# A change to a kernel

A Trainium2 kernel in raw Bass. Each change is traced through the code before it is run; then its result is given, and at the end why.

## The inputs

The reference program's inputs, by name, type and shape:

~~~text
L0_attn_x: float32 [4, 1024, 256]
L0_attn_in_proj_w: float32 [2176, 256]
L0_attn_conv_w: float32 [1024, 1, 4]
L0_attn_conv_b: float32 [1024]
L0_attn_A_param: float32 [16, 64, 64]
L0_attn_ln_w: float32 [1024]
L0_attn_ln_b: float32 [1024]
L0_attn_out_proj_w: float32 [256, 1024]
L0_ffn_router_weight: float32 [16, 256]
L0_ffn_e_bias: float32 [16]
L0_ffn_gate_w: float32 [16, 128, 256]
L0_ffn_up_w: float32 [16, 128, 256]
L0_ffn_down_w: float32 [16, 256, 128]
L0_ffn_sh_gate_w: float32 [256, 256]
L0_ffn_sh_up_w: float32 [256, 256]
L0_ffn_sh_down_w: float32 [256, 256]
~~~

## The kernel

This version passes the check below. Parts that the changes do not touch are left out, as marked.

~~~python
from contextlib import ExitStack
import concourse.bass as bass
from concourse import mybir
P = 128
D = 256
KT = D // P
TOK = 4096
TILE = 512
# ... lines 9 to 15 stand in the diff
RING = 4
LAG = 2
AHEAD = 4
# ... lines 19 to 21 left out
LN_EPS = 1e-5
DI = 1024
CT = DI // P
NST = 64
HALF = P // 2
TAPS = 4
# ... lines 28 to 30 left out
NCOL = 2 * DI + 2 * P
# ... lines 32 to 40 left out
    for par in range(2):
        body(par, par)
    with eng.Fori(1, NT // 2) as i:
        for par in range(2):
            body(i * 2 + par, par)
def ffn_block(nc, ctx, whole, consts, label, src, dst, gate_rows, w):
    ident = consts["ident"]
    def sb(name, shape, dt=F32):
        return ctx.enter_context(nc.sbuf_tensor(f"{label}_{name}", shape, dt))
# ... lines 50 to 56 left out
    wgu_hi = sb("wgu_hi", [P, NU, KT, 2, P], F32R)
    wgu_lo = sb("wgu_lo", [P, NU, KT, 2, P], F32R)
    wd_hi = sb("wd_hi", [P, NU, D], F32R)
    wd_lo = sb("wd_lo", [P, NU, D], F32R)
# ... lines 61 to 63 left out
    raw = sb("raw", [P, 4, 3 * D])
# ... lines 65 to 68 left out
    x_res = sb("x_res", [P, SUB, D])
# ... lines 70 to 96 left out
    gate_b = sb("gate_b", [P, RING, TILE])
    sg = sb("sg", [P, 2, TILE])
# ... lines 99 to 103 left out
    small_in = sem("small_in")
    w_hi_ready = sem("w_hi_ready")
    w_lo_ready = sem("w_lo_ready")
    init_done = sem("init_done")
    x_in = sem("x_in")
    res_in = sem("res_in")
    ln_read = sem("ln_read")
    var_ready = sem("var_ready")
    rstd_ready = sem("rstd_ready")
# ... lines 113 to 123 left out
    gate_in = [sem(f"gate_in{i}") for i in range(RING)]
    gu_ready = sem("gu_ready")
    silu_done = sem("silu_done")
    gated = sem("gated")
# ... lines 128 to 132 left out
    out_in_psum = sem("out_in_psum")
# ... lines 134 to 147 left out
    def _(sp):
# ... lines 149 to 152 left out
        def load_weights(n):
            if n >= 4:
                sp.wait_ge(w_lo_ready, 1 + n - 3)
            sp.dma_start(raw[:, n % 4, 0:2 * D], w["gate_up"][:, n, :]).then_inc(raw_in[n % 4], 16)
            sp.dma_start(raw[:, n % 4, 2 * D:3 * D], w["down"][:, n, :]).then_inc(raw_in[n % 4], 16)
# ... lines 158 to 167 left out
        def store_rows(t, par):
            if not isinstance(t, int):
                settle(sp)
            after(sp, gated, E * (t - 1))
            sp.wait_ge(combT_ready, t + 1)
            sp.dma_start(rows_v[par], combT[:]).then_inc(rows_out, 16)
# ... lines 174 to 184 left out
        def store(t):
# ... lines 186 to 188 left out
            sp.dma_start(to, x_res[:]).then_inc(stored, 16)
        def load_res(t):
            settle(sp)
# ... lines 192 to 207 stand in the diff
                    load_res(t)
            store_rows(t + 1, 1 - par)
# ... lines 210 to 215 left out
    def _(pool):
# ... lines 217 to 226 left out
        def split_low(n):
            pool.wait_ge(w_hi_ready, 1 + 2 * (n + 1))
            nc.gpsimd.tensor_tensor(wgu_lo[:, n].rearrange("p k g i -> p (k g i)"), raw[:, n % 4, 0:2 * D],
                                    wgu_hi[:, n].rearrange("p k g i -> p (k g i)").bitcast(F32), ALU.subtract)
            nc.gpsimd.tensor_tensor(wd_lo[:, n, :], raw[:, n % 4, 2 * D:3 * D], wd_hi[:, n, :].bitcast(F32),
                                    ALU.subtract).then_inc(w_lo_ready, 1)
        for n in range(AHEAD):
# ... lines 234 to 246 stand in the diff
    @block.scalar
    def _(act):
        act.wait_ge(small_in, 32)
        nc.scalar.copy(wr_hi[:], wr_raw[:]).then_inc(w_hi_ready, 1)
# ... lines 251 to 256 left out
        def copy_rows(t):
            act.wait_ge(comb_in_psum, t + 1)
            after(act, rows_out, 16 * t)
            nc.scalar.copy(combT[:], tr_ps[:, 0, 0:P]).then_inc(combT_ready, 1)
# ... lines 261 to 264 left out
        def split_high(n):
            act.wait_ge(raw_in[n % 4], 32 * (n // 4 + 1))
            nc.scalar.copy(wgu_hi[:, n].rearrange("p k g i -> p (k g i)"), raw[:, n % 4, 0:2 * D]).then_inc(w_hi_ready, 1)
            nc.scalar.copy(wd_hi[:, n, :], raw[:, n % 4, 2 * D:3 * D]).then_inc(w_hi_ready, 1)
# ... lines 269 to 279 stand in the diff
                act.wait_ge(gu_ready, NU * t + n + 1)
                nc.scalar.activation(sg[:, n % 2, :], gu_ps[:, n % 2, 0, :], ACT.Silu).then_inc(silu_done, 1)
                if n >= 1:
                    round_h(t, n - 1)
                elif not first:
                    round_h(t - 1, NU - 1)
                if n == 1 and not first:
# ... lines 287 to 292 stand in the diff
                    squash(t + 1)
                if n == 16:
# ... lines 295 to 299 left out
    def _(dve):
        links = [0]
        def link(ins):
            links[0] += 1
            ins.then_inc(chain, 1)
            dve.wait_ge(chain, links[0])
# ... lines 306 to 311 stand in the diff
        nc.vector.memset(h[:, 0, 0:1], 0.0).then_inc(h_ready, 1)
        nc.vector.memset(h[:, 1, 0:1], 0.0).then_inc(h_ready, 1)
# ... lines 314 to 318 left out
        def statistics(t):
            new_chain()
            dve.wait_ge(x_in, 16 * (t + 1))
            for s in range(SUB):
                link(nc.vector.bn_stats(bn[:, s, :], x_ln[:, s, :]))
            for s in range(SUB):
                link(nc.vector.bn_aggr(mv[:, s, :], bn[:, s, :]))
            nc.vector.tensor_scalar(var[:], mv[:, :, 1], LN_EPS, None, ALU.add).then_inc(var_ready, 1)
# ... lines 327 to 372 left out
        def route_weights():
# ... lines 374 to 379 left out
            link(nc.vector.tensor_scalar(trec[:], trec[:], 2.5, None, ALU.mult))
# ... lines 381 to 388 stand in the diff
                                    ALU.mult).then_inc(h_ready, 1)
        def rest_of_h(t, n):
            dve.wait_ge(h_hi_ready, NU * t + n + 1)
# ... lines 392 to 406 left out
        def tile(t, par):
            first = isinstance(t, int) and t == 0
            for n in range(NU):
                gate(t, n)
                if n >= 1:
# ... lines 412 to 417 stand in the diff
                    add_residual(t - 1)
# ... lines 419 to 434 left out
    def _(pe):
        def product(out, w_hi, w_lo, x_hi, x_lo, start, stop):
            nc.tensor.matmul(out, w_hi, x_hi, start=start, stop=False)
            nc.tensor.matmul(out, w_hi, x_lo, start=False, stop=False)
            return nc.tensor.matmul(out, w_lo, x_hi, start=False, stop=stop)
        def transpose_xn(t):
            pe.wait_ge(xn_ready, SUB * (t + 1))
            after(pe, out_ready, t - 1)
            for k in range(KT):
                for s in range(SUB):
                    last = nc.tensor.transpose(tr_ps[:, k, s * P:(s + 1) * P], xn[:, s, k * P:(k + 1) * P], ident[:])
            last.then_inc(xT_in_psum, 1)
# ... lines 447 to 457 left out
        def transpose_comb(t):
            pe.wait_ge(comb_ready, t + 1)
            nc.tensor.transpose(tr_ps[:, 0, 0:P], comb[:].rearrange("p s e -> p (s e)"), ident[:]).then_inc(comb_in_psum, 1)
# ... lines 461 to 477 left out
        def transpose_out(t):
            pe.wait_ge(oT_ready, t + 1)
            for s in range(SUB):
                for k in range(KT):
                    col = s * D + k * P
                    last = nc.tensor.transpose(tr_ps[:, col // TILE, col % TILE:col % TILE + P],
                                               oT[:, k, s * P:(s + 1) * P], ident[:])
            last.then_inc(out_in_psum, 1)
        def tile(t, par):
# ... lines 487 to 492 stand in the diff
                    down(t - 1, NU - LAG + n)
                if n == 2 and not first:
# ... lines 495 to 504 left out
        transpose_xn(0)
# ... lines 506 to 512 stand in the diff
        transpose_out(NT - 1)
def attn_block(nc, ctx, whole, consts, label, src, dst, scratch, w):
    ident = consts["ident"]
    def sb(name, shape, dt=F32):
        return ctx.enter_context(nc.sbuf_tensor(f"{label}_{name}", shape, dt))
# ... lines 518 to 521 left out
    mm_ps = psum("mm_ps", [P, 2, TILE])
    xu_ps = psum("xu_ps", [P, 2, TILE])
    zy_ps = psum("zy_ps", [P, 2, TILE])
    y_ps = psum("y_ps", [P, 2, TILE])
# ... lines 526 to 533 stand in the diff
    rate = sb("rate", [P, 1])
# ... lines 535 to 538 left out
    ones = sb("ones", [P, P])
    flag_f = sb("flag_f", [P, 2])
    flag = sb("flag", [P, 1], I32)
# ... lines 542 to 552 left out
    g1_hi = sb("g1_hi", [P, 2, TILE], F32R)
    g1_lo = sb("g1_lo", [P, 2, TILE], F32R)
    g23_hi = sb("g23_hi", [P, 2, TILE], F32R)
    g23_lo = sb("g23_lo", [P, 2, TILE], F32R)
# ... lines 557 to 561 left out
    raw = sb("raw", [P, 2, TAPS - 1 + TILE])
# ... lines 563 to 570 left out
    yn = sb("yn", [P, DI])
    ybn = sb("ybn", [P, 2, 6])
    ymv = sb("ymv", [P, 2])
    yvar = sb("yvar", [P, 1])
    yrstd = sb("yrstd", [P, 1])
    ynT_hi = sb("ynT_hi", [P, CT, P], F32R)
    ynT_lo = sb("ynT_lo", [P, CT, P], F32R)
    x_res = sb("x_res", [P, SUB, D])
    ga = sb("ga", [P, PAIRS])
    gs = sb("gs", [P, PAIRS])
# ... lines 581 to 591 stand in the diff
    def after(eng, name, count):
        if not isinstance(count, int) or count > 0:
            eng.wait_ge(s[name], count)
    def settle(eng):
# ... lines 596 to 606 stand in the diff
    def _(sp):
        def load_x(t):
            if isinstance(t, int):
                if t:
                    sp.wait_ge(s["ln_read"], t)
                sp.dma_start(x_ln[:], src_v[:, t * SUB:(t + 1) * SUB, :]).then_inc(s["x_in"], 16)
            else:
                at = sp.snap((t % NT) * SUB)
# ... lines 615 to 623 stand in the diff
        for i, name in enumerate(("conv_b", "ln_w", "ln_b")):
            sp.dma_start(vecs[:, i, :], w[name]).then_inc(s["small_in"], 16)
        sp.dma_start(ga[:], w["A_pairs"]).then_inc(s["ga_in"], 16)
# ... lines 627 to 635 stand in the diff
            if isinstance(t, int):
# ... lines 637 to 689 left out
    def _(pool):
        links = [0]
        def link(ins):
            links[0] += 1
            ins.then_inc(s["pchain"], 1)
            pool.wait_ge(s["pchain"], links[0])
# ... lines 696 to 698 left out
        G = nc.gpsimd
# ... lines 700 to 719 left out
        make(G.affine_select(out=causal[:], in_=causal[:], compare_op=ALU.is_ge, fill=0, base=0, pattern=[[1, P]],
                             channel_multiplier=-1))
        make(G.affine_select(out=pick[:, 0:1], in_=ones[:, 0:1], compare_op=ALU.is_ge, fill=0.0, base=HALF - 1,
                             pattern=[[0, 1]], channel_multiplier=-1))
        make(G.affine_select(out=pick[:, 1:2], in_=ones[:, 0:1], compare_op=ALU.is_ge, fill=0.0, base=-HALF,
                             pattern=[[0, 1]], channel_multiplier=1))
# ... lines 726 to 748 stand in the diff
            before = raw[:, j % 2, 0:TAPS - 1]
            end = raw[:, j % 2, TILE:TILE + TAPS - 1]
            if par == 0:
                link(G.tensor_tensor(carry[:, j, :], end, zeros[:], ALU.add))
                link(G.memset(before, 0.0))
# ... lines 754 to 788 stand in the diff
                                    ALU.add).then_inc(s["res_biased"], 1)
                with pool.If(general == 0):
                    pool.wait_ge(s["S_hi_ready"], c + 1)
                    G.tensor_tensor(S_lo[:], S[:], S_hi[:].bitcast(F32), ALU.subtract).then_inc(s["S_lo_ready"], 1)
# ... lines 793 to 796 left out
                if q == 3:
                    rest_of_m(t + 1, nx)
# ... lines 799 to 807 stand in the diff
    @block.scalar
    def _(act):
        A = nc.scalar
# ... lines 811 to 820 left out
        act.wait_ge(s["init_a"], 5)
        A.activation(ga[:], ga[:], ACT.Exp, scale=-1.0).then_inc(s["init_a"], 1)
        act.wait_ge(s["a_in"], 32)
# ... lines 824 to 834 stand in the diff
        def copy_bc(t, par, i):
# ... lines 836 to 838 left out
        def round_g(t, par):
            act.wait_ge(s["g_ready"], 3 * (t + 1))
            A.copy(g1_hi[:, par, :], g[:, 0, :]).then_inc(s["g_hi_ready"], 1)
            A.copy(g23_hi[:, 0, :], g[:, 1, :]).then_inc(s["g_hi_ready"], 1)
            A.copy(g23_hi[0:HALF, 1, :], g[0:HALF, 2, :]).then_inc(s["g_hi_ready"], 1)
        def round_bo(t, par):
            act.wait_ge(s["bo_in_psum"], t + 1)
            A.copy(bo_hi[:, par].rearrange("p q t -> p (q t)"), mm_ps[:, 0, :]).then_inc(s["bo_hi_ready"], 1)
        def round_m(t, par):
            act.wait_ge(s["m_masked"], t + 1)
            A.copy(m_hi[:, par], m_full[:]).then_inc(s["m_hi_ready"], 1)
# ... lines 850 to 856 left out
        def round_ynT(c):
            act.wait_ge(s["yn_in_psum"], c + 1)
            after(act, "out_in_psum", c)
            A.copy(ynT_hi[:].rearrange("p c t -> p (c t)"), zy_ps[:].rearrange("p b t -> p (b t)")).then_inc(s["ynT_hi_ready"], 1)
# ... lines 861 to 864 left out
        def silu_z(c):
            act.wait_ge(s["z_in_psum"], c + 1)
            after(act, "y_gated", c)
            A.activation(sz[:], zy_ps[:].rearrange("p b t -> p (b t)"), ACT.Silu).then_inc(s["z_ready"], 1)
        round_xT(0, 0)
        for i in range(2):
# ... lines 871 to 884 stand in the diff
        copy_xp(1, 0)
        copy_xp(1, 1)
        act.wait_ge(s["flag_ready"], 1)
        general = act.value_load(flag[0:1, 0:1], min_val=0, max_val=1)
        def tile(t, par):
# ... lines 890 to 895 stand in the diff
                    act.wait_ge(s["y_in_psum"], c + 1)
                    act.wait_ge(s["S_ready"], c + 1)
                    A.copy(S_hi[:], S[:]).then_inc(s["S_hi_ready"], 1)
# ... lines 899 to 906 stand in the diff
                        act.wait_ge(s["gbc_out"], 16 * (t + 1))
                        copy_bc(t + 1, nx, 0)
# ... lines 909 to 930 left out
    def _(dve):
        V = nc.vector
        links = [0]
        def link(ins):
            links[0] += 1
            ins.then_inc(s["chain"], 1)
            dve.wait_ge(s["chain"], links[0])
# ... lines 938 to 947 left out
            V.tensor_scalar(var[:], mv[:, :, 1], LN_EPS, None, ALU.add).then_inc(s["var_ready"], 1)
# ... lines 949 to 959 left out
        def rest_of_bo(t, par):
            dve.wait_ge(s["bo_hi_ready"], t + 1)
            V.tensor_tensor(bo_lo[:, par].rearrange("p q t -> p (q t)"), mm_ps[:, 0, :],
                            bo_hi[:, par].rearrange("p q t -> p (q t)").bitcast(F32), ALU.subtract).then_inc(s["bo_lo_ready"], 1)
        def mask_m(t, par):
            settle(dve)
            dve.wait_ge(s["m_in_psum"], t + 1)
            after(dve, "m_lo_ready", t)
            V.copy_predicated(m_full[:], causal[:].unsqueeze(1).broadcast_to([P, SUB, P]),
# ... lines 969 to 977 stand in the diff
                    link(ins)
            ins.then_inc(s["conv_done"], 1)
        def rest_of_ynT(c):
            dve.wait_ge(s["ynT_hi_ready"], c + 1)
            V.tensor_tensor(ynT_lo[:].rearrange("p c t -> p (c t)"), zy_ps[:].rearrange("p b t -> p (b t)"),
                            ynT_hi[:].rearrange("p c t -> p (c t)").bitcast(F32), ALU.subtract).then_inc(s["ynT_lo_ready"], 1)
# ... lines 984 to 990 stand in the diff
                             sz[:, 0:NST].unsqueeze(1).broadcast_to([P, CT, NST]), ALU.not_equal))
        link(V.tensor_reduce(flag_f[:, 0:1], S[:, 0:CT * NST], AX.X, ALU.max))
        dve.wait_ge(s["init_a"], 7)
        link(V.tensor_scalar(sz[:, NST:2 * NST], sz[:, NST:2 * NST], MAX_RATE, None, ALU.is_gt))
# ... lines 995 to 1018 stand in the diff
        def rest_of_X(c):
            dve.wait_ge(s["X_hi_ready"], c + 1)
            V.tensor_tensor(X_lo[:], xu_ps[:].rearrange("p b t -> p (b t)"), X_hi[:].bitcast(F32),
                            ALU.subtract).then_inc(s["X_lo_ready"], 1)
        rest_of_X(0)
        def tile(t, par):
            nx = 1 - par
            for q in range(SUB):
# ... lines 1027 to 1032 stand in the diff
                    link(V.tensor_copy(gb[0:HALF, :], gbc[0:HALF, 0, :]))
                    link(V.tensor_copy(gb[HALF:P, :], gbc[HALF:P, 1, :]))
# ... lines 1035 to 1058 left out
                        V.tensor_copy(S[:], u).then_inc(s["S_ready"], 1)
# ... lines 1060 to 1065 left out
                new_chain()
                dve.wait_ge(s["y_in_psum"], c + 1)
# ... lines 1068 to 1097 stand in the diff
    @block.tensor
    def _(pe):
        def product(out, w_hi, w_lo, x_hi, x_lo, start, stop):
            nc.tensor.matmul(out, w_hi, x_hi, start=start, stop=False)
            nc.tensor.matmul(out, w_hi, x_lo, start=False, stop=False)
            return nc.tensor.matmul(out, w_lo, x_hi, start=False, stop=stop)
        def transpose_xn(t):
            pe.wait_ge(s["xn_ready"], SUB * (t + 1))
            after(pe, "raw_ready", CT * t)
            for k in range(KT):
                for i in range(SUB):
                    last = nc.tensor.transpose(mm_ps[:, k, i * P:(i + 1) * P], xn[:, i, k * P:(k + 1) * P], ident[:])
            last.then_inc(s["xT_in_psum"], 1)
# ... lines 1111 to 1115 left out
        def project_bc(t, par):
            for i, col in enumerate((COL_BC, COL_CB)):
                if isinstance(t, int) and t == 0:
                    pe.wait_ge(s["xT_lo_ready"], 1)
                else:
                    pe.wait_ge(s["raw_ready"], CT * t + i + 1)
                project(mm_ps[:, i, :], col, par).then_inc(s["bc_in_psum"], 1)
        def project_x(t, par, j, before, count):
# ... lines 1124 to 1130 stand in the diff
            last.then_inc(s["bo_in_psum"], 1)
            for q in range(SUB):
                a = q * P
                for blk in range(2):
# ... lines 1135 to 1137 left out
                    last = product(mm_ps[:, 1, t0:t0 + HALF], b_hi, b_lo, g23_hi[0:HALF, 0, t0:t0 + HALF],
                                   g23_lo[0:HALF, 0, t0:t0 + HALF], True, True)
            last.then_inc(s["m_in_psum"], 1)
        def transpose_yn(c):
            pe.wait_ge(s["z_ready"], c + 2)
            pe.wait_ge(s["yn_ready"], c + 1)
            for j in range(CT):
                last = nc.tensor.transpose(zy_ps[:, j // SUB, (j % SUB) * P:(j % SUB + 1) * P], yn[:, j * P:(j + 1) * P], ident[:])
            last.then_inc(s["yn_in_psum"], 1)
        def project_out(c, left):
# ... lines 1148 to 1155 stand in the diff
                after(pe, "ynT_lo_ready", c - 1)
            col = COL_Z + n * TILE
            for k in range(KT):
                xh, xl = xT_hi[:, par, k, q * P:(q + 1) * P], xT_lo[:, par, k, q * P:(q + 1) * P]
                last = product(zy_ps[:, n, :], xh, xl, win_hi[:, k, col:col + TILE], win_lo[:, k, col:col + TILE],
# ... lines 1161 to 1163 left out
        def transpose_x(t, c, par, q):
# ... lines 1165 to 1168 left out
            else:
                pe.wait_ge(s["out_added"], c - 1)
            for j in range(CT):
                last = nc.tensor.transpose(xu_ps[:, j // SUB, (j % SUB) * P:(j % SUB + 1) * P],
# ... lines 1173 to 1205 stand in the diff
            for q in range(SUB):
# ... lines 1207 to 1212 stand in the diff
                with pe.Else():
                    if q == 0:
                        pe.wait_ge(s["bo_lo_ready"], t + 1)
                    for n in range(2):
                        cols = slice(n * TILE, (n + 1) * TILE)
                        last = product(xu_ps[:, n, :], bo_hi[:, par, q, :], bo_lo[:, par, q, :], X_hi[:, cols], X_lo[:, cols],
# ... lines 1219 to 1230 left out
                with pe.Else():
# ... lines 1232 to 1235 left out
                    for n in range(2):
                        cols = slice(n * TILE, (n + 1) * TILE)
                        last = product(y_ps[:, n, :], m_hi[:, par, q, :], m_lo[:, par, q, :], X_hi[:, cols], X_lo[:, cols],
                                       True, first)
                        if not first:
                            ca = slice(q * P, (q + 1) * P)
# ... lines 1242 to 1249 stand in the diff
                if q == 1:
                    project_x(t + 1, nx, 4, "raw_ready", CT * (t + 1) + 3)
# ... lines 1252 to 1273 left out
def program(nc, x, in_proj, out_proj, conv_w, conv_b, ln_w, ln_b, A, A_pairs, gate_up, down, router, e_bias, out):
# ... lines 1275 to 1280 left out
    with ExitStack() as whole:
        ident = whole.enter_context(nc.sbuf_tensor("ident", [P, P], F32))
# ... lines 1283 to 1295 left out
def kernel(**inputs):
# ... lines 1297 to 1300 left out
    def channels(name):
        a = i[name].reshape(CT, P, -1).transpose(1, 0, 2)
        return a if a.shape[2] > 1 else a[:, :, 0]
# ... lines 1304 to 1313 stand in the diff
        out_proj=i[attn + "out_proj_w"].reshape(D, CT, P).transpose(2, 1, 0),
        conv_w=channels(attn + "conv_w"),
# ... lines 1316 to 1318 left out
        A=i[attn + "A_param"].reshape(DI, NST),
        A_pairs=i[attn + "A_param"].reshape(PAIRS, P).T,
        gate_up=np.stack([gate, up], 1).reshape(NU, 2, P, KT, P).transpose(4, 0, 3, 1, 2).reshape(P, NU, 2 * D),
        down=down.transpose(2, 0, 1),
# ... lines 1323 to 1334 left out
~~~

## The check

Each version is built for the chip and then run in the instruction-level simulator with its race detector on. The run must end, and the outputs must be finite and agree with the reference within bounds. A version can fail by a data race, a semaphore race, a deadlock, NaN or inf, wrong values, a read of memory that it has not written, or a refusal by the build. The simulator fills memory that was never written with NaN and refuses most reads of bytes that still belong to an earlier tile. The race detector takes semaphore waits and drains, with what follows from them, as order. Queue order serves between TensorE's matmuls and transposes, except in the row-tile case below; on another engine it does not order a compute instruction's write after an earlier compute instruction's read, whatever the distance. It also counts as data races, when nothing orders them, two engines on one PSUM bank and 32-partition quadrant, reads included; two matmuls from different row tiles of one tiling mode into one bank and quadrant; and two Pool instructions in which different Q7 cores both read or both write the same 16 partitions, the cores being counted from each operand's start partition. A wait on an engine's compute instruction covers its earlier compute instructions. Most reads of SBUF or PSUM bytes last written under another tensor's name are refused, padding included.

## Change 1, to the kernel above

~~~diff
--- before.py
+++ after.py
@@ -9,7 +9,8 @@
 SUB = TILE // P
 NT = TOK // TILE
 E = 16
-NU = E + 2
+SH = 2
+NU = SH + E
 GROUPS = 4
 EPG = E // GROUPS
 HS = 3
@@ -192,16 +193,19 @@
             of = tile_of(src_v, t)
             after(sp, stored, 16 * t)
             sp.dma_start(x_res[:], of).then_inc(res_in, 16)
-        for n in range(4):
+        for n in range(AHEAD):
             load_weights(n)
-        store_rows(0, 0)
         def tile(t, par):
+            if isinstance(t, int) and t == 0:
+                for n in range(SH):
+                    load_weights(n + AHEAD)
+                store_rows(0, 0)
             for n in range(E):
                 if n == 0:
                     load_x(t + 1)
                 load_gate(t, par, n)
-                if isinstance(t, int) and t == 0 and n + 4 < NU:
-                    load_weights(n + 4)
+                if isinstance(t, int) and t == 0 and SH + n + AHEAD < NU:
+                    load_weights(SH + n + AHEAD)
                 if n == STORE_AT and not (isinstance(t, int) and t == 0):
                     store(t - 1)
                 if n == STORE_AT + 3:
@@ -234,13 +238,12 @@
             split_low(n)
         def tile(t, par):
             for n in range(NU):
-                if n < E:
+                if n >= SH:
+                    e = n - SH
                     pool.wait_ge(silu_done, NU * t + n + 1)
-                    pool.wait_ge(gate_in[n % RING], 16 * (E // RING * t + n // RING + 1))
-                    nc.gpsimd.tensor_tensor(sg[:, n % 2, :], sg[:, n % 2, :], gate_b[:, n % RING, :],
+                    pool.wait_ge(gate_in[e % RING], 16 * (E // RING * t + e // RING + 1))
+                    nc.gpsimd.tensor_tensor(sg[:, n % 2, :], sg[:, n % 2, :], gate_b[:, e % RING, :],
                                             ALU.mult).then_inc(gated, 1)
-                if isinstance(t, int) and t == 0 and n + AHEAD < NU:
-                    split_low(n + AHEAD)
                 if n == 2:
                     rstd_of(t + 1)
         pairs_of_tiles(pool, tile)
@@ -269,11 +272,12 @@
         def take_sum(t):
             act.wait_ge(down_done, NU * (t + 1) + HS)
             nc.scalar.mul(oT[:], acc_ps[:], 0.5).then_inc(oT_ready, 1)
+        split_high(0)
+        split_high(1)
         round_xT(0, 0)
         squash(0)
-        for n in range(AHEAD):
+        for n in range(2, AHEAD):
             split_high(n)
-        copy_rows(0)
         def tile(t, par):
             first = isinstance(t, int) and t == 0
             for n in range(NU):
@@ -287,6 +291,8 @@
                     take_sum(t - 1)
                 if first and n + AHEAD < NU:
                     split_high(n + AHEAD)
+                if first and n == 1:
+                    copy_rows(0)
                 if n == 7:
                     round_xT(t + 1, 1 - par)
                 if n == 9:
@@ -306,6 +312,13 @@
         def new_chain():
             dve.sem_clear(chain)
             links[0] = 0
+        def split_low(n):
+            dve.wait_ge(w_hi_ready, 1 + 2 * (n + 1))
+            dve.wait_ge(w_lo_ready, 1 + n)
+            nc.vector.tensor_tensor(wgu_lo[:, n].rearrange("p k g i -> p (k g i)"), raw[:, n % 4, 0:2 * D],
+                                    wgu_hi[:, n].rearrange("p k g i -> p (k g i)").bitcast(F32), ALU.subtract)
+            nc.vector.tensor_tensor(wd_lo[:, n, :], raw[:, n % 4, 2 * D:3 * D], wd_hi[:, n, :].bitcast(F32),
+                                    ALU.subtract).then_inc(w_lo_ready, 1)
         for g in range(GROUPS):
             link(nc.vector.memset(later[:, g:g + 1], float(GROUPS - 1 - g)))
         link(nc.vector.memset(seek[:], SENTINEL))
@@ -381,8 +394,8 @@
             nc.vector.tensor_tensor(comb[:, :, 0:E], picked[:], trec[:].unsqueeze(2).broadcast_to([P, SUB, E]),
                                     ALU.mult).then_inc(comb_ready, 1)
         def gate(t, n):
-            if n < E:
-                dve.wait_ge(gated, E * t + n + 1)
+            if n >= SH:
+                dve.wait_ge(gated, E * t + n - SH + 1)
             else:
                 dve.wait_ge(silu_done, NU * t + n + 1)
             nc.vector.tensor_tensor(h[:, n % HS, :], gu_ps[:, n % 2, 1, :], sg[:, n % 2, :],
@@ -412,6 +425,8 @@
                     rest_of_h(t, n - 1)
                 elif not first:
                     rest_of_h(t - 1, NU - 1)
+                if first and n + AHEAD < NU:
+                    split_low(n + AHEAD)
                 if n == 1:
                     statistics(t + 1)
                 if n == 3 and not first:
@@ -487,6 +502,8 @@
             first = isinstance(t, int) and t == 0
             for n in range(NU):
                 gate_up(t, par, n)
+                if first and n == 1:
+                    transpose_comb(0)
                 if n >= LAG:
                     down(t, n - LAG)
                 elif not first:
@@ -506,7 +523,6 @@
         pe.wait_ge(w_lo_ready, 1)
         router(0, 0)
         transpose_scores(0)
-        transpose_comb(0)
         pairs_of_tiles(pe, tile)
         for n in range(NU - LAG, NU):
             down(NT - 1, n)
@@ -526,8 +542,7 @@
     xs = sb("xs", [P, 2, CT, TILE])
     win_hi = sb("win_hi", [P, KT, NCOL], F32R)
     win_lo = sb("win_lo", [P, KT, NCOL], F32R)
-    wout_hi = sb("wout_hi", [P, CT, D], F32R)
-    wout_lo = sb("wout_lo", [P, CT, D], F32R)
+    wout = sb("wout", [P, CT, 2, D], F32R)
     taps = sb("taps", [P, CT, TAPS])
     vecs = sb("vecs", [P, 3, CT])
     bias_out = sb("bias_out", [P, D])
@@ -581,11 +596,11 @@
     gx, gb, gc, gh = (S[:, i * P:(i + 1) * P] for i in range(4))
     gbc = S[:, 4 * P:6 * P].rearrange("p (k t) -> p k t", k=2)
     pick = sb("pick", [P, 2])
-    names = """rate_ready w_in0 w_in1 small_in rate_in a_in ga_in w_hi w_lo init_p init_v init_a x_in ln_read var_ready rstd_ready
+    names = """rate_ready w_in0 w_in1 small_in rate_in a_in ga_in w_out w_hi w_lo w_lo_v init_p init_v init_a x_in ln_read var_ready rstd_ready
         xn_ready xT_in_psum xT_hi_ready xT_lo_ready bc_in_psum bc_copied g_ready g_hi_ready g_lo_ready bo_in_psum
-        bo_hi_ready bo_lo_ready m_in_psum m_masked m_hi_ready m_lo_ready xp_in_psum raw_ready tap0_ready conv_done
+        bo_hi_ready bo_lo_ready m_in_psum m_masked m_hi_ready m_lo_ready xp_in_psum raw_ready taps_ready conv_done
         xs_ready X_in_psum X_hi_ready X_lo_ready z_in_psum z_ready y_in_psum y_gated yvar_ready yrstd_ready yn_ready
-        yn_in_psum ynT_hi_ready ynT_lo_ready out_in_psum out_added u_in_psum S_ready S_hi_ready S_lo_ready
+        yn_in_psum ynT_hi_ready ynT_lo_ready out_in_psum half_added out_added u_in_psum S_ready S_hi_ready S_lo_ready
         res_in res_biased stored chain pchain flag_sum flag_ready bias_in_psum
         gx_out gbc_out gbc_in gx_in gh_ready pair_done gchain""".split()
     s = {n: sem(n) for n in names}
@@ -596,11 +611,13 @@
         eng.wait_ge(s["init_p"], INIT_P)
     src_v = src.rearrange("(s p) d -> p s d", p=P)
     dst_v = dst.rearrange("(s p) d -> p s d", p=P)
-    stage = xs[:].rearrange("p a c t -> p a (c t)")
+    HALF_COL = NCOL // 2
+    PIECES = [(HALF_COL, NCOL), (0, HALF_COL)]
+    stage = xs[:].rearrange("p a c t -> p (a c t)")
+    win_raw = [stage[:, n * KT * HALF_COL:(n + 1) * KT * HALF_COL].rearrange("p (k c) -> p k c", k=KT) for n in range(2)]
+    wout_raw = stage[:, KT * NCOL:KT * NCOL + CT * D].rearrange("p (c d) -> p c d", c=CT)
     xg = scratch["x_rows"]
     bcg = scratch["bc_rows"]
-    WP = 2
-    PIECES = [(0, 1152), (1152, 2304)]
     INIT_P = 15
     block = ctx.enter_context(nc.Block())
     @block.sync
@@ -615,9 +632,6 @@
                 sp.wait_ge(s["ln_read"], t)
                 sp.dma_start(x_ln[:], src_v[:, bass.ds(at, SUB), :]).then_inc(s["x_in"], 16)
         load_x(0)
-        for n, (a, b) in enumerate(PIECES):
-            sp.dma_start(stage[:, n, 0:KT * (b - a)].rearrange("p (k c) -> p k c", k=KT),
-                         w["in_proj"][:, :, a:b]).then_inc(s[f"w_in{n}"], 16)
         sp.dma_start(rate[0:HALF, :], w["A"][0, :].rearrange("(n o) -> n o", o=1)).then_inc(s["rate_in"], 16)
         sp.dma_start(rate[HALF:P, :], w["A"][0, :].rearrange("(n o) -> n o", o=1)).then_inc(s["rate_in"], 16)
         sp.dma_start(taps[:], w["conv_w"]).then_inc(s["small_in"], 16)
@@ -627,9 +641,10 @@
         sp.dma_start(S[:, 0:CT * NST].rearrange("p (j n) -> p j n", n=NST),
                      w["A"].rearrange("(j p) n -> p j n", p=P)).then_inc(s["a_in"], 16)
         sp.dma_start(sz[:, 0:NST], w["A"][0, :].partition_broadcast(P)).then_inc(s["a_in"], 16)
+        for n, (a, b) in enumerate(PIECES):
+            sp.dma_start(win_raw[n], w["in_proj"][:, :, a:b]).then_inc(s[f"w_in{n}"], 16)
+        sp.dma_start(wout_raw, w["out_proj"]).then_inc(s["w_out"], 16)
         load_x(1)
-        sp.wait_ge(s["w_lo"], 1)
-        sp.dma_start(stage[:, 0, 0:CT * D].rearrange("p (c d) -> p c d", c=CT), w["out_proj"]).then_inc(s["w_in0"], 16)
         sp.wait_ge(s["flag_ready"], 1)
         general = sp.value_load(flag[0:1, 0:1], min_val=0, max_val=1)
         def tile_of(v, t):
@@ -726,23 +741,23 @@
         def rstd_of(t):
             pool.wait_ge(s["var_ready"], t + 1)
             G.tensor_tensor(rstd[:], var[:], half_neg[:], ALU.pow).then_inc(s["rstd_ready"], 1)
-        def scale_bc(t, par):
+        def scale_bc(t, par, parts=range(3)):
             pool.wait_ge(s["bc_copied"], 2 * (t + 1))
-            for i, k in ((0, 0), (1, 1), (2, 0)):
-                n = HALF if i == 2 else P
+            for i in parts:
+                k, n = ((0, P), (1, P), (0, HALF))[i]
                 G.tensor_tensor(g[0:n, i, :].rearrange("p (q t) -> p q t", q=SUB),
                                 bc[0:n, k, :].rearrange("p (q t) -> p q t", q=SUB),
                                 tab[0:n, i, :].unsqueeze(1).broadcast_to([n, SUB, P]), ALU.mult).then_inc(s["g_ready"], 1)
-        def rest_of_g(t, par):
+        def rest_of_g(t, par, parts=range(3)):
             pool.wait_ge(s["g_hi_ready"], 3 * (t + 1))
-            for i, (gh_, gl_, n) in enumerate(((g1_hi[:, par, :], g1_lo[:, par, :], P),
-                                               (g23_hi[:, 0, :], g23_lo[:, 0, :], P),
-                                               (g23_hi[:, 1, :], g23_lo[:, 1, :], HALF))):
+            for i in parts:
+                gh_, gl_, n = ((g1_hi[:, par, :], g1_lo[:, par, :], P), (g23_hi[:, 0, :], g23_lo[:, 0, :], P),
+                               (g23_hi[:, 1, :], g23_lo[:, 1, :], HALF))[i]
                 G.tensor_tensor(gl_[0:n], g[0:n, i, :], gh_[0:n].bitcast(F32), ALU.subtract).then_inc(s["g_lo_ready"], 1)
         def rest_of_m(t, par):
             pool.wait_ge(s["m_hi_ready"], t + 1)
             G.tensor_tensor(m_lo[:, par], m_full[:], m_hi[:, par].bitcast(F32), ALU.subtract).then_inc(s["m_lo_ready"], 1)
-        def first_tap(t, par, j):
+        def first_taps(t, par, j):
             new_chain()
             settle(pool)
             pool.wait_ge(s["raw_ready"], CT * t + j + 1)
@@ -754,35 +769,37 @@
             else:
                 link(G.tensor_tensor(before, carry[:, j, :], zeros[:], ALU.add))
                 link(G.tensor_copy(carry[:, j, :], end))
-            G.tensor_scalar(xs[:, par, j, :], raw[:, j % 2, 0:TILE], taps[:, j, 0:1], vecs[:, 0, j:j + 1],
-                            ALU.mult, ALU.add).then_inc(s["tap0_ready"], 1)
+            acc = xs[:, par, j, :]
+            link(G.tensor_scalar(acc, raw[:, j % 2, 0:TILE], taps[:, j, 0:1], vecs[:, 0, j:j + 1], ALU.mult, ALU.add))
+            G.scalar_tensor_tensor(out=acc, in0=raw[:, j % 2, 1:1 + TILE], scalar=taps[:, j, 1:2], in1=acc,
+                                   op0=ALU.mult, op1=ALU.add).then_inc(s["taps_ready"], 1)
         pool.wait_ge(s["init_a"], 1)
         G.tensor_scalar(rate[:], rate[:], -1.0, -MAX_RATE, ALU.mult, ALU.max).then_inc(s["rate_ready"], 1)
         rstd_of(0)
-        for n, (a, b) in enumerate(PIECES):
-            pool.wait_ge(s["w_hi"], n + 1)
-            G.tensor_tensor(win_lo[:, :, a:b], stage[:, n, 0:KT * (b - a)].rearrange("p (k c) -> p k c", k=KT),
-                            win_hi[:, :, a:b].bitcast(F32), ALU.subtract).then_inc(s["w_lo"], 1)
-        pool.wait_ge(s["w_hi"], len(PIECES) + 1)
-        G.tensor_tensor(wout_lo[:], stage[:, 1, 0:CT * D].rearrange("p (c d) -> p c d", c=CT), wout_hi[:].bitcast(F32),
-                        ALU.subtract).then_inc(s["w_lo"], 1)
+        a, b = PIECES[1]
+        pool.wait_ge(s["w_hi"], 2)
+        G.tensor_tensor(win_lo[:, :, a:b], win_raw[1], win_hi[:, :, a:b].bitcast(F32), ALU.subtract).then_inc(s["w_lo"], 1)
         rstd_of(1)
         pool.wait_ge(s["init_a"], 4)
         pool.wait_ge(s["small_in"], 64)
-        scale_bc(0, 0)
-        rest_of_g(0, 0)
+        pool.wait_ge(s["w_lo_v"], 1)
         for j in range(CT):
-            first_tap(0, 0, j)
-            if j == 3:
-                rest_of_m(0, 0)
-        first_tap(1, 1, 0)
+            first_taps(0, 0, j)
+            if 1 <= j <= 3:
+                scale_bc(0, 0, (j - 1,))
+            if 4 <= j <= 6:
+                rest_of_g(0, 0, (j - 4,))
+        rest_of_m(0, 0)
+        pool.wait_ge(s["w_lo_v"], 2)
+        pool.wait_ge(s["init_a"], 8)
+        first_taps(1, 1, 0)
         pool.wait_ge(s["flag_ready"], 1)
         general = pool.value_load(flag[0:1, 0:1], min_val=0, max_val=1)
         def tile(t, par):
             nx = 1 - par
             for q in range(SUB):
                 c = SUB * t + q
-                first_tap(t + 1, nx, 2 * q + 1)
+                first_taps(t + 1, nx, 2 * q + 1)
                 if q == 1:
                     pool.wait_ge(s["res_in"], 16 * (t + 1))
                     G.tensor_tensor(x_res[:], x_res[:], bias_out[:].unsqueeze(1).broadcast_to([P, SUB, D]),
@@ -799,9 +816,9 @@
                 pool.wait_ge(s["yvar_ready"], c + 1)
                 G.tensor_tensor(yrstd[:], yvar[:], half_neg[:, 0:1], ALU.pow).then_inc(s["yrstd_ready"], 1)
                 if q < SUB - 1:
-                    first_tap(t + 1, nx, 2 * q + 2)
+                    first_taps(t + 1, nx, 2 * q + 2)
                 else:
-                    first_tap(t + 2, par, 0)
+                    first_taps(t + 2, par, 0)
                 if q == 1:
                     rstd_of(t + 2)
         pairs_of_tiles(pool, tile)
@@ -824,11 +841,7 @@
         A.activation(sz[:, NST:2 * NST], sz[:, 0:NST], ACT.Exp).then_inc(s["init_a"], 1)
         for n, (a, b) in enumerate(PIECES):
             act.wait_ge(s[f"w_in{n}"], 16)
-            A.copy(win_hi[:, :, a:b], stage[:, n, 0:KT * (b - a)].rearrange("p (k c) -> p k c", k=KT)).then_inc(s["w_hi"], 1)
-        act.wait_ge(s["bias_in_psum"], 1)
-        A.copy(bias_out[:], mm_ps[:, 0, 0:D]).then_inc(s["init_a"], 1)
-        act.wait_ge(s["init_v"], 2)
-        A.copy(wout_hi[:], stage[:, 1, 0:CT * D].rearrange("p (c d) -> p c d", c=CT)).then_inc(s["w_hi"], 1)
+            A.copy(win_hi[:, :, a:b], win_raw[n]).then_inc(s["w_hi"], 1)
         def round_xT(t, par):
             act.wait_ge(s["xT_in_psum"], t + 1)
             A.copy(xT_hi[:, par], mm_ps[:]).then_inc(s["xT_hi_ready"], 1)
@@ -871,14 +884,21 @@
             copy_bc(0, 0, i)
         copy_xp(0, 0)
         copy_xp(0, 1)
-        round_g(0, 0)
-        round_bo(0, 0)
-        round_m(0, 0)
         for j in range(2, CT):
+            if j == 2:
+                act.wait_ge(s["bias_in_psum"], 1)
+                A.copy(bias_out[:], y_ps[:, 0, 0:D]).then_inc(s["init_a"], 1)
             silu_x(0, 0, j - 2)
             copy_xp(0, j)
+            if j == 3:
+                act.wait_ge(s["init_v"], 2)
+                A.copy(wout[:, :, 0, :], wout_raw).then_inc(s["w_hi"], 1)
+            if j == 4:
+                round_g(0, 0)
+        round_bo(0, 0)
         silu_x(0, 0, CT - 2)
         silu_x(0, 0, CT - 1)
+        round_m(0, 0)
         round_xT(1, 1)
         round_X(0)
         silu_z(0)
@@ -890,6 +910,8 @@
             nx = 1 - par
             for q in range(SUB):
                 c = SUB * t + q
+                if not (isinstance(c, int) and c == 0):
+                    round_ynT(c - 1)
                 if q == 3:
                     round_xT(t + 2, par)
                 with act.If(general == 0):
@@ -899,8 +921,6 @@
                 if q == 1:
                     round_g(t + 1, nx)
                 silu_x(t + 1, nx, 2 * q)
-                if not (isinstance(c, int) and c == 0):
-                    round_ynT(c - 1)
                 if q == 0:
                     with act.If(general == 1):
                         settle(act)
@@ -969,9 +989,9 @@
                               mm_ps[:, 1, :].rearrange("p (q t) -> p q t", q=SUB)).then_inc(s["m_masked"], 1)
         def convolve(t, par, j):
             new_chain()
-            dve.wait_ge(s["tap0_ready"], CT * t + j + 1)
+            dve.wait_ge(s["taps_ready"], CT * t + j + 1)
             acc = xs[:, par, j, :]
-            for k in range(1, TAPS):
+            for k in range(2, TAPS):
                 ins = V.scalar_tensor_tensor(out=acc, in0=raw[:, j % 2, k:k + TILE], scalar=taps[:, j, k:k + 1], in1=acc,
                                              op0=ALU.mult, op1=ALU.add)
                 if k < TAPS - 1:
@@ -984,7 +1004,11 @@
         def add_out(t, c, q):
             dve.wait_ge(s["out_in_psum"], c + 1)
             dve.wait_ge(s["res_biased"], t + 1)
+            V.tensor_tensor(x_res[:, q, :], xu_ps[:, 0, D:2 * D], x_res[:, q, :], ALU.add).then_inc(s["half_added"], 1)
+            dve.wait_ge(s["half_added"], c + 1)
             V.tensor_tensor(x_res[:, q, :], xu_ps[:, 0, 0:D], x_res[:, q, :], ALU.add).then_inc(s["out_added"], 1)
+        statistics(0)
+        normalize(0)
         dve.wait_ge(s["a_in"], 32)
         link(V.tensor_tensor(S[:, 0:CT * NST].rearrange("p (j n) -> p j n", n=NST),
                              S[:, 0:CT * NST].rearrange("p (j n) -> p j n", n=NST),
@@ -995,24 +1019,24 @@
         link(V.tensor_reduce(flag_f[:, 1:2], sz[:, NST:2 * NST], AX.X, ALU.max))
         V.tensor_tensor(flag_f[:, 0:1], flag_f[:, 0:1], flag_f[:, 1:2], ALU.add).then_inc(s["init_v"], 1)
         dve.wait_ge(s["flag_sum"], 1)
-        V.tensor_scalar(flag[:], mm_ps[:, 1, 0:1], 0.5, None, ALU.is_gt).then_inc(s["flag_ready"], 1)
-        statistics(0)
-        normalize(0)
-        dve.wait_ge(s["w_in0"], 32)
-        dve.wait_ge(s["small_in"], 64)
-        dve.wait_ge(s["bias_in_psum"], 1)
-        dve.wait_ge(s["w_lo"], 2)
-        V.tensor_tensor(stage[:, 1, 0:CT * D].rearrange("p (c d) -> p c d", c=CT),
-                        stage[:, 0, 0:CT * D].rearrange("p (c d) -> p c d", c=CT),
-                        vecs[:, 1, :].unsqueeze(2).broadcast_to([P, CT, D]), ALU.mult).then_inc(s["init_v"], 1)
+        V.tensor_scalar(flag[:], zy_ps[:, 0, 0:1], 0.5, None, ALU.is_gt).then_inc(s["flag_ready"], 1)
+        a, b = PIECES[0]
+        dve.wait_ge(s["w_hi"], 1)
+        V.tensor_tensor(win_lo[:, :, a:b], win_raw[0], win_hi[:, :, a:b].bitcast(F32), ALU.subtract).then_inc(s["w_lo_v"], 1)
         rest_of_xT(0, 0)
         statistics(1)
         normalize(1)
         for j in range(CT):
+            if j == 2:
+                dve.wait_ge(s["bias_in_psum"], 1)
+                V.tensor_tensor(wout_raw, wout_raw, vecs[:, 1, :].unsqueeze(2).broadcast_to([P, CT, D]),
+                                ALU.mult).then_inc(s["init_v"], 1)
+            if j == 5:
+                dve.wait_ge(s["w_hi"], 3)
+                V.tensor_tensor(wout[:, :, 1, :], wout_raw, wout[:, :, 0, :].bitcast(F32), ALU.subtract).then_inc(s["w_lo_v"], 1)
             convolve(0, 0, j)
-            if j == 1:
-                rest_of_bo(0, 0)
-                mask_m(0, 0)
+        rest_of_bo(0, 0)
+        mask_m(0, 0)
         rest_of_xT(1, 1)
         dve.wait_ge(s["flag_ready"], 1)
         general = dve.value_load(flag[0:1, 0:1], min_val=0, max_val=1)
@@ -1027,6 +1051,8 @@
                 c = SUB * t + q
                 start = isinstance(c, int) and c == 0
                 first = par == 0 and q == 0
+                if not start:
+                    rest_of_ynT(c - 1)
                 with dve.If(general == 1):
                     new_chain()
                     dve.wait_ge(s["gbc_in"], 16 * (c + 1))
@@ -1068,30 +1094,28 @@
                 dve.wait_ge(s["z_ready"], c + 1)
                 after(dve, "yn_in_psum", c)
                 V.tensor_tensor(yn[:], y_ps[:].rearrange("p b t -> p (b t)"), sz[:], ALU.mult).then_inc(s["y_gated"], 1)
-                if not start:
-                    rest_of_ynT(c - 1)
                 if q == 2:
                     rest_of_bo(t + 1, nx)
                     mask_m(t + 1, nx)
                 convolve(t + 1, nx, 2 * q + 1)
                 new_chain()
                 dve.wait_ge(s["y_gated"], c + 1)
-                for i in range(2):
-                    link(V.bn_stats(ybn[:, i, :], yn[:, i * TILE:(i + 1) * TILE]))
-                link(V.bn_aggr(ymv[:], ybn[:]))
-                V.tensor_scalar(yvar[:], ymv[:, 1:2], LN_EPS, None, ALU.add).then_inc(s["yvar_ready"], 1)
-                if q == 1:
-                    statistics(t + 2)
+                link(V.bn_stats(ybn[:, 0, :], yn[:, 0:TILE]))
                 if not start:
                     if q:
                         add_out(t, c - 1, q - 1)
                     else:
                         add_out(t - 1, c - 1, SUB - 1)
+                link(V.bn_stats(ybn[:, 1, :], yn[:, TILE:2 * TILE]))
+                link(V.bn_aggr(ymv[:], ybn[:]))
+                V.tensor_scalar(yvar[:], ymv[:, 1:2], LN_EPS, None, ALU.add).then_inc(s["yvar_ready"], 1)
                 dve.wait_ge(s["yrstd_ready"], c + 1)
                 V.tensor_scalar(yn[:], yn[:], ymv[:, 0:1], yrstd[:, 0:1], ALU.subtract, ALU.mult).then_inc(s["yn_ready"], 1)
+                rest_of_X(c + 1)
+                if q == 1:
+                    statistics(t + 2)
                 if q == 2:
                     normalize(t + 2)
-                rest_of_X(c + 1)
         pairs_of_tiles(dve, tile)
         rest_of_ynT(SUB * NT - 1)
         add_out(NT - 1, SUB * NT - 1, SUB - 1)
@@ -1124,7 +1148,7 @@
             pe.wait_ge(s[before], count)
             project(mm_ps[:, j % 2, :], j * P, par).then_inc(s["xp_in_psum"], 1)
         def decays(t, par):
-            pe.wait_ge(s["raw_ready"], CT * t + (2 if isinstance(t, int) and t == 0 else 6))
+            pe.wait_ge(s["raw_ready"], CT * t + (CT if isinstance(t, int) and t == 0 else 6))
             pe.wait_ge(s["g_lo_ready"], 3 * (t + 1))
             for q in range(SUB):
                 last = nc.tensor.transpose(mm_ps[:, 0, q * P:(q + 1) * P], g[:, 1, q * P:(q + 1) * P], ident[:])
@@ -1148,8 +1172,10 @@
             pe.wait_ge(s["ynT_lo_ready"], c + 1)
             pe.wait_ge(s[left], c + 2)
             for j in range(CT):
-                last = product(xu_ps[:, 0, 0:D], ynT_hi[:, j, :], ynT_lo[:, j, :], wout_hi[:, j, :], wout_lo[:, j, :],
-                               j == 0, j == CT - 1)
+                nc.tensor.matmul(xu_ps[:, 0, :], ynT_hi[:, j, :], wout[:, j].rearrange("p h d -> p (h d)"),
+                                 start=(j == 0), stop=False)
+                last = nc.tensor.matmul(xu_ps[:, 0, 0:D], ynT_lo[:, j, :], wout[:, j, 0, :], start=False,
+                                        stop=(j == CT - 1))
             last.then_inc(s["out_in_psum"], 1)
         def project_z(c, par, q, n):
             if n == 0:
@@ -1173,33 +1199,35 @@
                                            xs[:, par, j, q * P:(q + 1) * P], ident[:])
             last.then_inc(s["X_in_psum"], 1)
         pe.wait_ge(consts["ident_ready"], consts["ident_count"])
+        transpose_xn(0)
         pe.wait_ge(s["init_v"], 1)
         pe.wait_ge(s["init_p"], INIT_P)
-        nc.tensor.matmul(mm_ps[:, 1, 0:1], ones[:], flag_f[:, 0:1], start=True, stop=True).then_inc(s["flag_sum"], 1)
-        pe.wait_ge(s["w_in0"], 32)
-        pe.wait_ge(s["small_in"], 64)
-        pe.wait_ge(s["flag_ready"], 1)
-        for j in range(CT):
-            last = nc.tensor.matmul(mm_ps[:, 0, 0:D], vecs[:, 2, j:j + 1].broadcast_to([P, P]),
-                                    stage[:, 0, j * D:(j + 1) * D], start=(j == 0), stop=(j == CT - 1))
-        last.then_inc(s["bias_in_psum"], 1)
-        pe.wait_ge(s["init_a"], 8)
-        transpose_xn(0)
-        pe.wait_ge(s["w_lo"], 3)
+        nc.tensor.matmul(zy_ps[:, 0, 0:1], ones[:], flag_f[:, 0:1], start=True, stop=True).then_inc(s["flag_sum"], 1)
+        pe.wait_ge(s["w_lo_v"], 1)
         project_bc(0, 0)
+        pe.wait_ge(s["w_lo"], 1)
         project_x(0, 0, 0, "bc_copied", 1)
         project_x(0, 0, 1, "bc_copied", 2)
+        pe.wait_ge(s["w_out"], 16)
+        pe.wait_ge(s["small_in"], 64)
+        for j in range(CT):
+            last = nc.tensor.matmul(y_ps[:, 0, 0:D], vecs[:, 2, j:j + 1].broadcast_to([P, P]), wout_raw[:, j, :],
+                                    start=(j == 0), stop=(j == CT - 1))
+        last.then_inc(s["bias_in_psum"], 1)
+        for j in range(2, CT):
+            project_x(0, 0, j, "raw_ready", j - 1)
         decays(0, 0)
-        project_x(0, 0, 2, "bo_lo_ready", 1)
-        project_x(0, 0, 3, "m_masked", 1)
-        for j in range(4, CT):
-            project_x(0, 0, j, "raw_ready", j - 1)
+        pe.wait_ge(s["bo_lo_ready"], 1)
+        pe.wait_ge(s["m_masked"], 1)
         transpose_xn(1)
+        pe.wait_ge(s["flag_ready"], 1)
         project_z(0, 0, 0, 0)
         transpose_x(0, 0, 0, 0)
         project_z(0, 0, 0, 1)
         for j in range(2):
             project_x(1, 1, j, "xT_lo_ready", 2)
+        pe.wait_ge(s["init_a"], 8)
+        pe.wait_ge(s["w_lo_v"], 2)
         general = pe.value_load(flag[0:1, 0:1], min_val=0, max_val=1)
         def tile(t, par):
             nx = 1 - par
@@ -1207,6 +1235,8 @@
                 c = SUB * t + q
                 start = isinstance(c, int) and c == 0
                 first = par == 0 and q == 0
+                if not start:
+                    transpose_yn(c - 1)
                 pe.wait_ge(s["X_lo_ready"], c + 1)
                 with pe.If(general == 1):
                     nc.tensor.matmul(xu_ps[:, 0, 0:2], ones[:], pick[:], start=True, stop=True).then_inc(s["u_in_psum"], 1)
@@ -1242,8 +1272,6 @@
                             last = product(y_ps[:, n, :], g1_hi[HALF:P, par, ca], g1_lo[HALF:P, par, ca],
                                            S_hi[HALF:P, cols], S_lo[HALF:P, cols], False, True)
                     last.then_inc(s["y_in_psum"], 1)
-                if not start:
-                    transpose_yn(c - 1)
                 if q == 0:
                     project_bc(t + 1, nx)
                     project_x(t + 1, nx, 2, "bc_copied", 2 * (t + 1) + 1)
@@ -1304,10 +1332,10 @@
     attn, ffn = "L0_attn_", "L0_ffn_"
     w_in = i[attn + "in_proj_w"]
     w_in = np.concatenate([w_in, w_in[COL_BC + NST:COL_BC + 2 * NST], w_in[COL_BC:COL_BC + NST]])
-    halves = (NU - E, P, D)
-    gate = np.concatenate([i[ffn + "gate_w"], i[ffn + "sh_gate_w"].reshape(halves)])
-    up = np.concatenate([i[ffn + "up_w"], i[ffn + "sh_up_w"].reshape(halves)])
-    down = np.concatenate([i[ffn + "down_w"], i[ffn + "sh_down_w"].reshape(D, 2, P).transpose(1, 0, 2)])
+    halves = (SH, P, D)
+    gate = np.concatenate([i[ffn + "sh_gate_w"].reshape(halves), i[ffn + "gate_w"]])
+    up = np.concatenate([i[ffn + "sh_up_w"].reshape(halves), i[ffn + "up_w"]])
+    down = np.concatenate([i[ffn + "sh_down_w"].reshape(D, SH, P).transpose(1, 0, 2), i[ffn + "down_w"]])
     arrays = dict(
         x=i[attn + "x"].reshape(TOK, D),
         in_proj=w_in.reshape(NCOL, KT, P).transpose(2, 1, 0),
~~~

### Trace

1. The diff in order.
- Constants: `SH = 2`, `NU = SH + E`; shared units come first.
- FFN sp: weights 4 and 5 load before `store_rows(0, 0)`, then `SH + n + AHEAD`.
- FFN pool: gates only `n >= SH`, index `e`; loses `split_low(n + AHEAD)`.
- FFN act: `split_high(0..1)` earlier, `copy_rows(0)` at unit 1.
- FFN dve: own `split_low`, `gated` offset by SH. FFN pe: `transpose_comb(0)` at unit 1.
- Attention: `wout` merged; `stage` flat over `xs`; semaphores `w_out`, `w_lo_v`, `taps_ready`, `half_added`; pool does two taps; prologue reordered; flag sum in `zy_ps`, bias in `y_ps`; out projection is 512 wide; yn transposes, `round_ynT` and `rest_of_ynT` move to the start of a step; `add_out` sits between the two `bn_stats`.
- Host: weights concatenated shared first.

2. FFN weights. Can `w_lo_ready` be met by the wrong increment? Pool brings it to 1+4=5. DVE `split_low(4)` waits `w_lo_ready >= 5` and `w_hi_ready >= 11`, then gives 6; `split_low(5)` waits 6 and `split_low(17)` waits 18. The two engines' increments are strictly ordered. Reuse of `raw`: `load_weights(8)` waits 6, which is `split_low(4)`, the last reader of slot 0. The sp loop loads 6+n for n=0..11, ending at 17=NU-1; none is skipped.

3. Does the first FFN tile deadlock? sp: loads 4 (w_lo 2) and 5 (w_lo 3), both from Pool's prologue, then `store_rows(0, 0)` waits `combT_ready`. ACT unit 1 runs silu(1), `round_h(0, 0)`, `split_high(5)` with data already loaded, then `copy_rows(0)`. It waits for `transpose_comb(0)`, issued after `gate_up(0,1)`. DVE unit 0 runs `split_low(4)`, needing ACT's unit 0. DVE unit 1's `statistics(1)` waits for `load_x(1)` behind `store_rows(0,0)`, which depends on nothing later in DVE. Middle trip: sp step 4 loads weight 10, waits w_lo 8, which is `split_low(6)` at DVE unit 2; ACT needs weight 10 at unit 6. No cycle.

4. Can PE's `transpose_xn(1)` overwrite `tr_ps` while ACT's `copy_rows(0)` reads it? It waits `xn_ready` 8. That follows `rstd_of(1)` on Pool at n=2, and Pool first waits `silu_done >= 3`; ACT's third silu comes after `copy_rows(0)`. A wait on a compute instruction covers its engine's earlier compute instructions, so the read is ordered.

5. Gate indices. Unit 2 takes e=0 and `gate_b[0]`, `gate_in` 16; unit 17 takes e=15, ring 3, 16*(3+1). DVE waits `E * t + n - SH + 1`: 1 at unit 2, 16 at unit 17. Units 0 and 1 wait `silu_done`. Host order puts shared weights at 0 and 1, so values match.

6. Staging. `xs` has 2*8*512=8192 columns. `win_raw[0]` is 0..2303, `win_raw[1]` 2304..4607, `wout_raw` 4608..6655. `xs[0, j]` is j*512. Pool's j=0..4 taps overwrite `win_raw[0]`; Pool waits `w_lo_v` 1, issued by DVE after `w_hi` 1. j=4..7 and `xs[1,0]` overwrite `win_raw[1]`, read by Pool itself. Queue order would not serve, but `first_taps` waits `raw_ready`, which follows ACT's copy, PE's `project_x` and PE's `w_lo` 1 wait. `xs[1,1..4]` overwrites `wout_raw`; Pool waits `w_lo_v` 2 first, which follows `w_hi` 3 and `bias_in_psum`.

7. Columns. BC columns (2048 up) lie in piece (1152, 2304); PE waits `w_lo_v` 1 before `project_bc`. x columns 0..1023 lie in the other piece; `w_lo` 1 precedes `project_x`. z straddles both, after both waits. Out weights: DVE scales `wout_raw` after `bias_in_psum`, itself after `w_out` 16 and `small_in` 64; ACT waits `init_v` 2; DVE waits `w_hi` 3; PE waits `w_lo_v` 2 before the tiles.

8. Prologue order. DVE `normalize(0)` needs Pool's `rstd_of(0)`, ahead of its `w_hi` wait. PE transposes xn, then flag: `init_v` 1 follows on DVE. ACT j=4: `copy_xp(0,4)` gives raw_ready 5, then `round_g` waits g_ready 3, given by Pool after taps j=3 (raw_ready 4). Pool j=4 then finds g_hi 3. `decays` waits raw_ready 8 and g_lo 3 (Pool j=6); ACT passes copy_xp 7 before `round_bo`. DVE runs rest_of_bo after convolve 7, and ACT reaches `round_m` after silu 7. `init_a` counts 5, 6, 7, then bias 8. It drains.

9. PSUM reuse. The flag in `zy_ps` is read before `flag_ready`, awaited before `project_z`. The bias in `y_ps` is read before `init_a` 8, awaited before the tiles. `mm_ps` in `decays` starts after eight raw copies.

10. Two-tap Pool step. The first tap is linked on `pchain`; `scalar_tensor_tensor` then reads `acc`. DVE starts at k=2 after `taps_ready`, links k=2, ends at k=3. Is this instruction allowed on Pool? Operands are SBUF fp32 with a [P,1] scalar; the Trainium skill does not list it for GpSimd and does not forbid it. This stays a small build risk.

11. Out projection. Per j, `ynT_hi` times [hi|lo] fills columns 0..511, one bank; `ynT_lo` times hi adds to 0..255. The Trainium skill's PSUM page says `first_mm` clears the bank's bits, later matmuls accumulate, and `last_mm` has no effect, so columns 256..511 never seeing stop is harmless on the chip. `add_out` adds both halves: hi·hi + lo·hi + hi·lo, the old sum. `half_added` is waited at its own count (c+1), ordering the read of `x_res`; `out_added` frees the bank.

12. Moved yn work. PE step c starts with `transpose_yn(c-1)`: `z_ready` c+1 and `yn_ready` c, both from step c-1. `round_ynT(c-1)` waits out_in_psum c-1, from PE step c-1; `rest_of_ynT` follows it. Could `add_out(c-1)` before `yvar_ready` hang? It needs `project_out(c-1)`, whose ynT parts are ready at the step's start; `res_biased` at q=1 is issued on Pool before its yvar wait, as are S_lo and `rest_of_m`. Only yrstd and `first_taps(2q+2)`, used next step, follow yvar. The exact place of `project_out` is left out; the printed waits show no cycle.

13. Chains: `bn_stats` for half 0 is linked, `add_out` does not touch `chain`, half 1 and aggr are linked. `statistics` clears the chain only after every link was awaited.

14. No fault is established. The riskiest access is Pool's write of `xs` over staged weights, closed by the `w_lo_v` and `raw_ready` waits; residual doubt is Pool's `scalar_tensor_tensor` and waits on lines left out. The forecast is a pass.

Verdict before the run: it passes the check (chance of passing: 75 in 100).

### Result

The version was refused by the build.

~~~text
ValueError: I-4984: Engine Pool is invalid for TensorScalarPtr instruction. Must be DVE. A scalar_tensor_tensor runs only on the Vector engine (DVE), and the compiler refuses the program. Use nc.vector.scalar_tensor_tensor
  line 1320, in program: attn_block(nc, ctx, whole, consts, "at", x1, x2,
  line 704, in attn_block: @block.gpsimd
  line 787, in _: first_taps(0, 0, j)
  line 774, in first_taps: G.scalar_tensor_tensor(out=acc, in0=raw[:, j % 2, 1:1 + TILE], scalar=taps[:, j, 1:2], in1=acc,
~~~

## Trying a fix

Step 10 of the trace named this doubt, the two-tap Pool step. I-4984 makes it a refusal: line 774 in `first_taps`, reached from line 787, `first_taps(0, 0, j)`, issues `G.scalar_tensor_tensor`, allowed only on DVE. Tap 1 must return to `convolve`; a Pool product buffer would need unproven SBUF space.

~~~diff
--- before.py
+++ after.py
@@ -771,7 +771,6 @@
                 link(G.tensor_copy(carry[:, j, :], end))
             acc = xs[:, par, j, :]
-            link(G.tensor_scalar(acc, raw[:, j % 2, 0:TILE], taps[:, j, 0:1], vecs[:, 0, j:j + 1], ALU.mult, ALU.add))
-            G.scalar_tensor_tensor(out=acc, in0=raw[:, j % 2, 1:1 + TILE], scalar=taps[:, j, 1:2], in1=acc,
-                                   op0=ALU.mult, op1=ALU.add).then_inc(s["taps_ready"], 1)
+            G.tensor_scalar(acc, raw[:, j % 2, 0:TILE], taps[:, j, 0:1], vecs[:, 0, j:j + 1],
+                            ALU.mult, ALU.add).then_inc(s["taps_ready"], 1)
         pool.wait_ge(s["init_a"], 1)
         G.tensor_scalar(rate[:], rate[:], -1.0, -MAX_RATE, ALU.mult, ALU.max).then_inc(s["rate_ready"], 1)
@@ -992,5 +991,5 @@
             dve.wait_ge(s["taps_ready"], CT * t + j + 1)
             acc = xs[:, par, j, :]
-            for k in range(2, TAPS):
+            for k in range(1, TAPS):
                 ins = V.scalar_tensor_tensor(out=acc, in0=raw[:, j % 2, k:k + TILE], scalar=taps[:, j, k:k + 1], in1=acc,
                                              op0=ALU.mult, op1=ALU.add)
~~~

No printed Pool line issues `scalar_tensor_tensor` any longer. `taps_ready` still rises once per call, and `convolve` waits for it before adding taps 1, 2 and 3, with the first two linked. No buffer or count is added. Hidden until now are the new prologue order, the `xs` staging and the output projection, whose columns 256 to 511 never see `stop=True`; left-out waits could matter there. The balance favours a pass. Chance of passing: 76 in 100.

The patched version passed the check.

The pass confirms that the refused instruction was the only fault the check finds; the patched version was not run on a chip. The patch cures it, but gives up one part of the change: tap 1 is back on DVE, so Pool again adds only tap 0. The name `taps_ready` stays, though it now counts one tap. A Pool product buffer was ruled out for "unproven SBUF space", which rests on left-out lines and was not tested.

## Why change 1 failed

The rule that decides the case comes from the build's message: a scalar_tensor_tensor runs only on the Vector engine. It is a rule about the engine and the instruction, so shapes, semaphores and schedule play no part. Before the change these lines kept to it: Pool ended with a `G.tensor_scalar`, and `convolve` issued every `scalar_tensor_tensor` through `V`.

On a chip. The build refuses this version, so no program exists and nothing reaches a chip.

The trace in hindsight. Step 10 asked the right question, "Is this instruction allowed on Pool?", and then treated having found no prohibition as near-permission. Step 14 carried that "residual doubt" into a forecast of a pass.

The printed kernel gave a hint. Its Pool code uses `tensor_tensor`, `tensor_scalar`, `tensor_copy`, `memset` and `affine_select`, while `scalar_tensor_tensor` is printed only as `V.scalar_tensor_tensor` in `convolve`. The change moved that operation to an engine with no printed precedent for it. That is not proof, but it called for more weight than "a small build risk".

The `w_lo_ready` values, the staging columns and the gate indices hold when redone. Step 12 has a slip that does not bear on the result: it says that only yrstd and `first_taps(2q+2)`, used next step, follow Pool's yvar wait. At `q == 1` `rstd_of(t + 2)` follows it too, at `q == 3` the call is `first_taps(t + 2, par, 0)`, and yrstd is used by the Vector engine in the same step, after `yvar_ready`. The patched version keeps this order and passes.

To carry over. When a change moves an operation from one engine to another, check that the new engine accepts that very instruction: `scalar_tensor_tensor` is accepted only on the Vector engine, although Pool accepts `tensor_scalar` and `tensor_tensor`.
